# GpSimd-side hold after semaphore waits in the neighbour-gather loop of a fused two-layer graph and expert kernel

A Trainium2 kernel in raw Bass, reviewed for correctness before it was run.

## The reference

~~~python
import numpy as np
import jax
import jax.numpy as jnp
def _softmax(x, axis=-1):
    return jax.nn.softmax(x, axis=axis)
def _gelu(x):
    return jax.nn.gelu(x, approximate=True)
def _silu(x):
    return jax.nn.silu(x)
def _sigmoid(x):
    return jax.nn.sigmoid(x)
def _layernorm(x, axis=-1, eps=1e-05):
    m = jnp.mean(x, axis=axis, keepdims=True)
    v = jnp.var(x, axis=axis, keepdims=True)
    return (x - m) / jnp.sqrt(v + eps)
def _scatter_add(tgt, idx, src, axis=0):
    return tgt.at[idx].add(src)
def _segment_sum(src, seg, n):
    return jax.ops.segment_sum(src, seg, n)
kernel_name = 'mk_adj_ffn_d2_adj_r2_0c82df'
def setup_inputs(seed: int=0):
    np.random.seed(seed)
    _w = jnp.asarray
    def _rec_inputs():
        import jax
        import jax.numpy as jnp
        _gk = jax.random.key(seed)
        x = -0.0005146 + 1 * jax.random.normal(jax.random.fold_in(_gk, 1), (8, 1024, 128), jnp.float32)
        _w = (1.0 + jnp.arange(1024, dtype=jnp.float32)) ** (-0.5)
        _w = _w / _w.mean()
        _pij = jnp.clip(0.00390625 * _w[:, None] * _w[None, :], 0.0, 1.0)
        _a = jax.random.uniform(jax.random.fold_in(_gk, 2), (8, 1024, 1024)) < _pij
        adj = _a.astype(jnp.int32)
        return (x, adj)
    x, adj = _rec_inputs()
    def _L0_gnn_setup():
        import jax, jax.numpy as jnp
        import numpy as np
        B, N, C, OUT, S = (4, 1024, 128, 128, 25)
        DENSITY = 0.008
        key = jax.random.key(seed)
        kA, kX, kW = jax.random.split(key, 3)
        A = jax.random.bernoulli(kA, DENSITY, (B, N, N)).astype(jnp.int32)
        X = jax.random.normal(kX, (B, N, C), dtype=jnp.float32)
        W = jax.random.normal(kW, (2 * C, OUT), dtype=jnp.float32) * np.float32(1.0 / np.sqrt(2 * C))
        b = jnp.zeros((OUT,), dtype=jnp.float32)
        return {'A': A, 'X': X, 'W': W, 'b': b}
    _L0_gnn_all = _L0_gnn_setup()
    _L0_gnn_in = {k: v for k, v in _L0_gnn_all.items() if k in ('W', 'b')}
    del _L0_gnn_all
    def _L0_ffn_setup():
        import jax, jax.numpy as jnp
        import numpy as np
        TOP_K = 2
        key = jax.random.key(seed)
        ks = jax.random.split(key, 4)
        B, L, D, H, E = (8, 2048, 128, 512, 8)
        s = 0.02
        return {'x': jax.random.normal(ks[0], (B, L, D), jnp.float32), 'Wg': jax.random.normal(ks[1], (D, E), jnp.float32) * s, 'bg': jnp.zeros((E,), jnp.float32), 'W1': jax.random.normal(ks[2], (E, D, H), jnp.float32) * s, 'b1': jnp.zeros((E, H), jnp.float32), 'W2': jax.random.normal(ks[3], (E, H, D), jnp.float32) * s, 'b2': jnp.zeros((E, D), jnp.float32)}
    _L0_ffn_all = _L0_ffn_setup()
    _L0_ffn_in = {k: v for k, v in _L0_ffn_all.items() if k in ('Wg', 'bg', 'W1', 'b1', 'W2', 'b2')}
    del _L0_ffn_all
    def _L1_gnn_setup():
        import jax, jax.numpy as jnp
        import numpy as np
        UNITS = 128
        NUM_HEADS = 8
        HEAD_DIM = UNITS // NUM_HEADS
        B, N = (8, 1024)
        key = jax.random.key(seed)
        ks = jax.random.split(key, 7)
        node_features = jax.random.normal(ks[0], (B, N, UNITS), dtype=jnp.float32)
        adjacency_matrix = jax.random.randint(ks[1], (B, N, N), 0, 2, dtype=jnp.int32)
        s = 1.0 / np.sqrt(UNITS)
        Wq = jax.random.normal(ks[2], (UNITS, UNITS), dtype=jnp.float32) * s
        Wk = jax.random.normal(ks[3], (UNITS, UNITS), dtype=jnp.float32) * s
        Wv = jax.random.normal(ks[4], (UNITS, UNITS), dtype=jnp.float32) * s
        Wo = jax.random.normal(ks[5], (UNITS, UNITS), dtype=jnp.float32) * s
        bo = jnp.zeros((UNITS,), dtype=jnp.float32)
        return {'node_features': node_features, 'adjacency_matrix': adjacency_matrix, 'Wq': Wq, 'Wk': Wk, 'Wv': Wv, 'Wo': Wo, 'bo': bo}
    _L1_gnn_all = _L1_gnn_setup()
    _L1_gnn_in = {k: v for k, v in _L1_gnn_all.items() if k in ('Wq', 'Wk', 'Wv', 'Wo', 'bo')}
    del _L1_gnn_all
    def _L1_ffn_setup():
        import jax, jax.numpy as jnp
        import numpy as np
        E, D, H, TOP_K = (6, 128, 128, 2)
        ROUTER_H = D // 2
        key = jax.random.key(seed)
        ks = jax.random.split(key, 12)
        s = 1.0 / np.sqrt(D)
        sh = 1.0 / np.sqrt(H)
        sr = 1.0 / np.sqrt(ROUTER_H)
        return {'features': jax.random.normal(ks[0], (8, 2048, D), dtype=jnp.float32), 'router_w1': jax.random.uniform(ks[1], (D, ROUTER_H), jnp.float32, -s, s), 'router_b1': jnp.zeros((ROUTER_H,), jnp.float32), 'router_w2': jax.random.uniform(ks[2], (ROUTER_H, E), jnp.float32, -sr, sr), 'router_b2': jnp.zeros((E,), jnp.float32), 'expert_w1': jax.random.uniform(ks[3], (E, D, H), jnp.float32, -s, s), 'expert_b1': jnp.zeros((E, H), jnp.float32), 'expert_w2': jax.random.uniform(ks[4], (E, H, H), jnp.float32, -sh, sh), 'expert_b2': jnp.zeros((E, H), jnp.float32), 'expert_w3': jax.random.uniform(ks[5], (E, H, D), jnp.float32, -sh, sh), 'expert_b3': jnp.zeros((E, D), jnp.float32)}
    _L1_ffn_all = _L1_ffn_setup()
    _L1_ffn_in = {k: v for k, v in _L1_ffn_all.items() if k in ('router_w1', 'router_b1', 'router_w2', 'router_b2', 'expert_w1', 'expert_b1', 'expert_w2', 'expert_b2', 'expert_w3', 'expert_b3')}
    del _L1_ffn_all
    return {'x': x, 'adj': adj, 'L0_gnn_W': _L0_gnn_in['W'], 'L0_gnn_b': _L0_gnn_in['b'], 'L0_ffn_Wg': _L0_ffn_in['Wg'], 'L0_ffn_bg': _L0_ffn_in['bg'], 'L0_ffn_W1': _L0_ffn_in['W1'], 'L0_ffn_b1': _L0_ffn_in['b1'], 'L0_ffn_W2': _L0_ffn_in['W2'], 'L0_ffn_b2': _L0_ffn_in['b2'], 'L1_gnn_Wq': _L1_gnn_in['Wq'], 'L1_gnn_Wk': _L1_gnn_in['Wk'], 'L1_gnn_Wv': _L1_gnn_in['Wv'], 'L1_gnn_Wo': _L1_gnn_in['Wo'], 'L1_gnn_bo': _L1_gnn_in['bo'], 'L1_ffn_router_w1': _L1_ffn_in['router_w1'], 'L1_ffn_router_b1': _L1_ffn_in['router_b1'], 'L1_ffn_router_w2': _L1_ffn_in['router_w2'], 'L1_ffn_router_b2': _L1_ffn_in['router_b2'], 'L1_ffn_expert_w1': _L1_ffn_in['expert_w1'], 'L1_ffn_expert_b1': _L1_ffn_in['expert_b1'], 'L1_ffn_expert_w2': _L1_ffn_in['expert_w2'], 'L1_ffn_expert_b2': _L1_ffn_in['expert_b2'], 'L1_ffn_expert_w3': _L1_ffn_in['expert_w3'], 'L1_ffn_expert_b3': _L1_ffn_in['expert_b3']}
def reference(x, adj, L0_gnn_W, L0_gnn_b, L0_ffn_Wg, L0_ffn_bg, L0_ffn_W1, L0_ffn_b1, L0_ffn_W2, L0_ffn_b2, L1_gnn_Wq, L1_gnn_Wk, L1_gnn_Wv, L1_gnn_Wo, L1_gnn_bo, L1_ffn_router_w1, L1_ffn_router_b1, L1_ffn_router_w2, L1_ffn_router_b2, L1_ffn_expert_w1, L1_ffn_expert_b1, L1_ffn_expert_w2, L1_ffn_expert_b2, L1_ffn_expert_w3, L1_ffn_expert_b3):
    import jax
    import jax.numpy as jnp
    def _L0_gnn_ref(A, X, W, b):
        import jax, jax.numpy as jnp
        import numpy as np
        B, N, C, OUT, S = (4, 1024, 128, 128, 25)
        DENSITY = 0.008
        mask = A != 0
        neg_inf = jnp.float32(-jnp.inf)
        pri = -jnp.arange(N, dtype=jnp.float32)
        scores = jnp.where(mask, pri, neg_inf)
        vals, idx = jax.lax.top_k(scores, S)
        valid = vals > neg_inf
        feats = jax.vmap(lambda x, i: x[i])(X, idx)
        feats = jnp.where(valid[..., None], feats, neg_inf)
        agg = feats.max(axis=2)
        degree = mask.sum(axis=-1)
        agg = jnp.where((degree <= S)[..., None], jnp.maximum(agg, 0.0), agg)
        h = jnp.concatenate([X, agg], axis=-1)
        out = jax.nn.relu(jnp.einsum('bnf,fo->bno', h, W) + b)
        return out
    def _L0_ffn_ref(x, Wg, bg, W1, b1, W2, b2):
        import jax, jax.numpy as jnp
        import numpy as np
        TOP_K = 2
        B, L, D = x.shape
        E = W1.shape[0]
        xf = x.reshape(-1, D)
        gate_logits = xf @ Wg + bg
        top_w, top_i = jax.lax.top_k(gate_logits, TOP_K)
        top_w = jax.nn.softmax(top_w, axis=-1)
        w_dense = jnp.sum(jax.nn.one_hot(top_i, E, dtype=xf.dtype) * top_w[..., None], axis=1)
        out = jnp.zeros_like(xf)
        for e in range(E):
            h = jax.nn.gelu(xf @ W1[e] + b1[e], approximate=False)
            out = out + w_dense[:, e:e + 1] * (h @ W2[e] + b2[e])
        return out.reshape(B, L, D)
    def _L1_gnn_ref(node_features, adjacency_matrix, Wq, Wk, Wv, Wo, bo):
        import jax, jax.numpy as jnp
        import numpy as np
        UNITS = 128
        NUM_HEADS = 8
        HEAD_DIM = UNITS // NUM_HEADS
        B, N = (8, 1024)
        b, n, _ = node_features.shape
        h, d = (NUM_HEADS, HEAD_DIM)
        q = (node_features @ Wq).reshape(b, n, h, d).transpose(0, 2, 1, 3)
        k = (node_features @ Wk).reshape(b, n, h, d).transpose(0, 2, 1, 3)
        v = (node_features @ Wv).reshape(b, n, h, d).transpose(0, 2, 1, 3)
        scores = jnp.einsum('bhqd,bhkd->bhqk', q, k) / jnp.sqrt(jnp.float32(d))
        mask = adjacency_matrix[:, None, :, :] > 0
        scores = jnp.where(mask, scores, jnp.float32(-1000000000.0))
        w = jax.nn.softmax(scores, axis=-1)
        ctx = jnp.einsum('bhqk,bhkd->bhqd', w, v)
        ctx = ctx.transpose(0, 2, 1, 3).reshape(b, n, h * d)
        return ctx @ Wo + bo
    def _L1_ffn_ref(features, router_w1, router_b1, router_w2, router_b2, expert_w1, expert_b1, expert_w2, expert_b2, expert_w3, expert_b3):
        import jax, jax.numpy as jnp
        import numpy as np
        E, D, H, TOP_K = (6, 128, 128, 2)
        ROUTER_H = D // 2
        rh = jax.nn.relu(features @ router_w1 + router_b1)
        expert_logits = jax.nn.softmax(rh @ router_w2 + router_b2, axis=-1)
        top_w, top_i = jax.lax.top_k(expert_logits, TOP_K)
        routing_weights = jax.nn.softmax(top_w, axis=-1)
        h1 = jax.nn.relu(jnp.einsum('bsd,edh->bseh', features, expert_w1) + expert_b1)
        h2 = jax.nn.relu(jnp.einsum('bseh,ehf->bsef', h1, expert_w2) + expert_b2)
        expert_out = jnp.einsum('bsef,efo->bseo', h2, expert_w3) + expert_b3
        sel = jnp.take_along_axis(expert_out, top_i[:, :, :, None], axis=2)
        combined = jnp.sum(sel * routing_weights[..., None], axis=2)
        return combined
    x = x + _L0_gnn_ref(adj, _layernorm(x, axis=-1), L0_gnn_W, L0_gnn_b)
    x = x + _L0_ffn_ref(_layernorm(x, axis=-1), L0_ffn_Wg, L0_ffn_bg, L0_ffn_W1, L0_ffn_b1, L0_ffn_W2, L0_ffn_b2)
    x = x + _L1_gnn_ref(_layernorm(x, axis=-1), adj, L1_gnn_Wq, L1_gnn_Wk, L1_gnn_Wv, L1_gnn_Wo, L1_gnn_bo)
    x = x + _L1_ffn_ref(_layernorm(x, axis=-1), L1_ffn_router_w1, L1_ffn_router_b1, L1_ffn_router_w2, L1_ffn_router_b2, L1_ffn_expert_w1, L1_ffn_expert_b1, L1_ffn_expert_w2, L1_ffn_expert_b2, L1_ffn_expert_w3, L1_ffn_expert_b3)
    return x
_drawn_inputs = setup_inputs
def setup_inputs(seed=0):
    import zlib
    import numpy as np
    out = dict(_drawn_inputs(seed))
    spreads = {'L0_gnn_b': (0.0, 0.1),
     'L0_ffn_bg': (0.0, 0.1),
     'L0_ffn_b1': (0.0, 0.433),
     'L0_ffn_b2': (0.0, 0.1),
     'L1_gnn_bo': (0.0, 0.1),
     'L1_ffn_router_b1': (0.0, 0.1),
     'L1_ffn_router_b2': (0.0, 0.276),
     'L1_ffn_expert_b1': (0.0, 0.8),
     'L1_ffn_expert_b2': (0.0, 0.38),
     'L1_ffn_expert_b3': (0.0, 0.1)}
    factors = {}
    for name, (base, spread) in spreads.items():
        noise = np.random.default_rng([zlib.crc32(name.encode()), seed]).standard_normal(out[name].shape)
        drawn = base * np.exp(spread * noise) if base else spread * noise
        out[name] = jnp.asarray(drawn.astype(out[name].dtype))
    for name, factor in factors.items():
        out[name] = (out[name] * factor).astype(out[name].dtype)
    return out
~~~

## The kernel before

This version passed the check below.

Parts that the change does not touch are left out, as marked.

~~~python
from contextlib import ExitStack
import concourse.bass as bass
from concourse import mybir
F32 = mybir.dt.float32
BF16 = mybir.dt.bfloat16
F16 = mybir.dt.float16
U8 = mybir.dt.uint8
I32 = mybir.dt.int32
U32 = mybir.dt.uint32
ALU = mybir.AluOpType
ACT = mybir.ActivationFunctionType
AX = mybir.AxisListType
GRAPHS, NODES, C = 8, 1024, 128
P = 128
TILES = NODES // P
HALF = 512
HTILES = HALF // P
SLOTS = 25
TOP = 32
ROUNDS = TOP // 8
ROWS = NODES + 1
E0, HID0 = 8, 512
HC = HID0 // P
E1, RH = 6, 64
EP = 8
HEADS, D = 8, 16
PARTS = 3
PAIRS = 6
QPART = [0, 1, 0, 1, 2, 0]
KPART = [0, 0, 1, 1, 0, 2]
SROWS = PAIRS * D
GH = 4
BIG = float(2 ** 30)
LOWEST = -3.0e38
EPS = 1e-5
# ... lines 36 to 38 left out
CLASS_SLOTS = (8, 16)
GROUPS = [(qh, g) for qh in range(2) for g in range(2)]
BANKS = {"A": 2, "H": 2, "Y": 2}
COURSE = {
# ... lines 43 to 58 left out
EXPERTS = ("up0", "down0", "u1", "u2", "y1")
LEAD = {"u1": 10.0, "u2": 10.0, "y1": 10.0}
EAGER = {"acc0": 3.0, "acc1": 3.0, "find": 2.0, "pmax": 2.0, "s": 1.2}
# ... lines 62 to 200 left out
EMPTIES = {"acc0": lambda step: ("y0", step[1]), "acc1": lambda step: ("y1", step[1]),
# ... lines 202 to 205 left out
LATER = {"y0", "y1", "av", "ctx", "proj", "lg0", "lg1", "wT", "gnn", "b", "qk", "mT"}
# ... lines 207 to 264 left out
def signals(step):
    k = step[0]
    H = lambda *key: [("H", key, 1)]
    Y = lambda *key: [("Y", key, 1)]
    A = lambda *key: [("A", key, 1)]
# ... lines 270 to 362 left out
    def __init__(self, before, att, unit, near, load):
        self.att, self.unit, self.near, self.load = att, unit, near, load
        self.steps = schedule(att, unit, near, load)
        self.start = dict(before)
        self.place, self.bank, ring = {}, {}, dict(before["ring"])
        count = {}
        for step in self.steps:
            for name, key, much in signals(step):
                if name in BANKS:
                    n = ring.get(name, 0)
                    ring[name] = n + 1
                    self.bank[key] = f"{name}{n % BANKS[name]}"
                    name = "bank"
                    count[self.bank[key]] = count.get(self.bank[key], 0) + 1
                    self.place[name, key] = count[self.bank[key]]
                else:
                    count[name] = count.get(name, 0) + much
                    self.place[name, key] = count[name]
        self.count = count
        self.ring = ring
    def after(self, times):
        if times > 1:
            assert all((self.ring[n] - self.start["ring"].get(n, 0)) % BANKS[n] == 0 for n in self.ring)
        end = {n: self.start.get(n, 0) + times * c for n, c in self.count.items()}
        return {**self.start, **end, "ring": self.ring}
def graph_kernel(nc, x, adj, gW, gb, Wg, bg, W1, b1, W2, b2, Wq, Wk, Wv, Wo, bo,
                 rw1, rb1, rw2, rb2, ew1, eb1, ew2, eb2, ew3, eb3, out):
    ctx = ExitStack()
    with ctx:
        def sb(name, shape, dt=F32):
            return ctx.enter_context(nc.sbuf_tensor(name, shape, dt))
        def sem(name):
            return ctx.enter_context(nc.semaphore(name))
        table = nc.dram_tensor("table", (ROWS, C), F32, kind="Internal").ap()
        parts_dram = nc.dram_tensor("parts_dram", (2, PARTS, P, NODES), BF16, kind="Internal").ap()
        gW_sb = sb("gW_sb", [P, 2, C])
        Wg_sb = sb("Wg_sb", [P, E0])
        W1_sb = sb("W1_sb", [P, E0, HID0])
        W2_sb = sb("W2_sb", [P, E0, HC, C])
        Wat_sb = sb("Wat_sb", [P, 4, C])
        rw1_sb = sb("rw1_sb", [P, RH])
        rw2_sb = sb("rw2_sb", [RH, E1])
        ew_sb = sb("ew_sb", [P, 3, E1, C])
        gb_b = sb("gb_b", [P, C])
        bo_b = sb("bo_b", [P, C])
        bg_b = sb("bg_b", [P, E0])
        rb2_b = sb("rb2_b", [P, E1])
        bias_T = sb("bias_T", [P, P])
        EB1, EB2, RB1 = E0 * HC, E0 * HC + E1, E0 * HC + 2 * E1
        bias_diag = sb("bias_diag", [2 * TILES * EP, HTILES, C])
        ident = sb("ident", [P, P])
        identb = sb("identb", [P, P], BF16)
        countdown = sb("countdown", [P, NODES], F16)
        eidx = sb("eidx", [P, TILES, EP])
        ones = sb("ones", [P, 1])
        less = sb("less", [P, 2])
        pool_pad = sb("pool_pad", [1, 4])
        dve_pad = sb("dve_pad", [1, 4])
        xn0 = sb("xn0", [P, TILES, C])
        adj_sb = sb("adj_sb", [P, NODES], I32)
        score = sb("score", [P, NODES], F16)
        edges = sb("edges", [P, NODES], U8)
        degree = sb("degree", [P, 1])
        excess = sb("excess", [P, 2])
        above = sb("above", [1, 2])
        above_sum = sb("above_sum", [1, 1])
        degree_class = sb("degree_class", [1, TILES], I32)
        top = sb("top", [P, 2, TOP])
        slot_idx = sb("slot_idx", [P, TILES, SLOTS], U32)
        floor = sb("floor", [P, TILES])
        keeps = [sb(f"keep{i}", [P, TILES]) for i in range(3)]
        G = sb("G", [P, 2, SLOTS, C])
        agg = sb("agg", [P, TILES, C])
        res_b = sb("res_b", [P, TILES, C])
        res_n = sb("res_n", [P, TILES, C])
        res_f = sb("res_f", [P, TILES, C])
        xn = sb("xn", [P, TILES, C])
        XT = sb("XT", [P, NODES])
        XT2 = sb("XT2", [P, NODES])
        XB = sb("XB", [P, NODES])
        sts = [sb(f"st{i}", [P, TILES, 6]) for i in range(2)]
        mvs = [sb(f"mv{i}", [P, TILES, 2]) for i in range(2)]
        sds = [sb(f"sd{i}", [P, TILES]) for i in range(2)]
        sqs = [sb(f"sq{i}", [P, TILES]) for i in range(2)]
        rstd = sb("rstd", [P, TILES])
        lg = sb("lg", [P, TILES, EP])
        ex = sb("ex", [P, TILES, EP])
        pr_sb = sb("pr_sb", [P, TILES, EP])
        best = sb("best", [P, TILES, EP])
        besti = sb("besti", [P, TILES, EP], U32)
        bestf = sb("bestf", [P, TILES, EP])
        dlt = sb("dlt", [P, TILES])
        ed = sb("ed", [P, TILES])
        w1st = sb("w1st", [P, TILES])
        w2nd = sb("w2nd", [P, TILES])
        pick = sb("pick", [P, 2, TILES, EP])
        wts = [sb(f"wts{i}", [P, P // EP, EP]) for i in range(2)]
        WT = sb("WT", [2 * TILES * EP, P])
        tmp = sb("tmp", [P, HALF])
        bias_rows = tmp[:, 0:P]
        zrows = tmp[0:1, P:2 * P]
        HB = sb("HB", [P, 2, HC, HALF])
        adjm = sb("adjm", [P, NODES], I32)
        drop = sb("drop", [P, TILES])
        mask = sb("mask", [P, TILES, NODES], BF16)
        QS = sb("QS", [P, HEADS, NODES], BF16)
        KS = sb("KS", [P, HEADS, NODES], BF16)
        VS = sb("VS", [P, TILES, HEADS * (D + 1) + 32 - (D + 1)])
        VH = VS[:, :, 0:HEADS * (D + 1)].rearrange("p t (h e) -> p t h e", e=D + 1)
        parts = sb("parts", [P, PARTS, NODES], BF16)
        MX = sb("MX", [P, HEADS, TILES])
        mrest = sb("mrest", [P, HEADS * TILES])
        mparts = sb("mparts", [P, PARTS, P], BF16)
        mT = sb("mT", [P, PARTS, P], BF16)
        rden = sb("rden", [P, HTILES, GH])
        XF = mask[:, TILES - 2:TILES, :].rearrange("p a n -> p (a n)").bitcast(F32)
        parts_words = parts[:, :, :].rearrange("p k n -> p (k n)").bitcast(F32)
        XQ = parts_words[:, 0:NODES].rearrange("p (t c) -> p t c", c=C)
        HE = parts_words.rearrange("p (k n) -> p k n", n=HALF)
        rest = tmp
        CT = tmp
        junk = tmp[:, :].bitcast(BF16)
        ctxT = XT2[:, 0:HALF]
        ctxn = XT2[:, HALF:NODES].rearrange("p (t c) -> p t c", c=C)
        ring_banks = {
            "A": [ctx.enter_context(nc.psum_tensor(f"PA{i}", [P, NODES], F32)) for i in range(2)],
            "H": [ctx.enter_context(nc.psum_tensor(f"PH{i}", [P, HALF], F32)) for i in range(2)],
            "Y": [ctx.enter_context(nc.psum_tensor(f"PY{i}", [P, HALF], F32)) for i in range(2)],
        }
        full = {f"{n}{i}": sem(f"psum_{n}{i}_full") for n, r in ring_banks.items() for i in range(len(r))}
        free = {f"{n}{i}": sem(f"psum_{n}{i}_free") for n, r in ring_banks.items() for i in range(len(r))}
        s_w = sem("weights_loaded")
        s_const = sem("constants_made")
        s_ident = sem("identity_zeroed")
        s_made = sem("vector_constants_made")
        s_btp = sem("bias_transposed")
        s_bt = sem("bias_columns_copied")
        S = {name: sem(words) for name, words in {
            "var": "variance_ready", "sq": "deviation_ready", "xn0": "normed_input_ready",
            "xn": "normed_ready", "x1": "gnn_done", "xin": "x_loaded",
            "took": "residual_taken", "resx": "residual_loaded", "tab": "table_stored",
            "adj": "adjacency_loaded", "adjf": "adjacency_used",
            "adjm": "mask_adjacency_loaded", "adjmf": "mask_adjacency_used",
            "idx": "slot_indices_ready", "gat0": "neighbours_fetched0", "gat1": "neighbours_fetched1",
            "dg": "degree_excess_ready", "cat": "degree_class_ready", "aggr": "aggregate_ready", "q1": "first_part_ready",
            "parts": "parts_ready", "pd": "parts_stored", "stack0": "stacks_loaded0", "stack1": "stacks_loaded1",
            "dl": "router_input_ready", "ed": "router_exp_ready", "wts": "expert_weights_ready",
            "mp": "max_parts_ready", "ms": "max_rows_stacked", "out": "stored"}.items()}
        state = {n: 1 for n in free} | {"out": 16, "ring": {}}
        passes = []
        for g in range(-3, GRAPHS):
            parts_of = (g >= 0, 0 <= g + 1 < GRAPHS, 0 <= g + 2 < GRAPHS, g + 3 < GRAPHS)
            if g > 0 and all(parts_of):
                continue
            passes.append((g, Pass(state, *parts_of)))
            loops = GRAPHS - 3 if all(parts_of) else 1
            state = passes[-1][1].after(loops)
        def over_passes(eng, body):
            for g, ps in passes:
                if g == 0:
                    with eng.Fori(0, GRAPHS - 3) as b:
                        body(ps, b, b)
                else:
                    body(ps, 0, g)
        def reached(ps, turn, name, key=None):
            here = ps.place[name, key] if key is not None else 0
            return turn * ps.count.get(name, 0) + (ps.start.get(name, 0) + here)
        def at(ps, turn, name, key=None):
            return S[name], reached(ps, turn, name, key)
        def psum(ps, key):
            return ring_banks[ps.bank[key][0]][int(ps.bank[key][1])]
        def ring_place(ps, turn, key):
            name = ps.bank[key]
            return name, turn * ps.count[name] + (ps.start[name] + ps.place["bank", key])
        def is_free(ps, turn, key):
            name, v = ring_place(ps, turn, key)
            return free[name], v - 1
        def is_taken(ps, turn, key):
            name, v = ring_place(ps, turn, key)
            return free[name], v
        def is_full(ps, turn, key):
            name, v = ring_place(ps, turn, key)
            return full[name], v - 1
        def filled(ps, key):
            return full[ps.bank[key]], 1
        def emptied(ps, key):
            return free[ps.bank[key]], 1
        x_v = x.rearrange("b (t p) c -> b p t c", p=P)
        adj_v = adj.rearrange("b (t p) m -> b t p m", p=P)
        out_v = out.rearrange("b (t p) c -> b p t c", p=P)
        parts_v = parts_dram.rearrange("s k (h d) n -> s k d h n", d=D)
        half = [slice(0, HALF), slice(HALF, NODES)]
        htiles = [slice(0, HTILES), slice(HTILES, TILES)]
        block = ctx.enter_context(nc.Block())
        def settled(eng, place):
            name, value = place
            return name, value if isinstance(value, int) else eng.snap(value)
        def held_by(eng, pad, pool=False):
            if pool:
                eng.tensor_tensor(pad[0:1, 0:1], pad[0:1, 1:2], pad[0:1, 2:3], ALU.add)
                eng.drain()
            else:
                eng.memset(pad[0:1, 0:1], 0.0)
        loads = [
            (gW_sb[:, :, :], gW.rearrange("(k p) c -> p k c", p=P)), (Wg_sb[:, :], Wg),
            (W1_sb[:, :, :], W1.rearrange("e p h -> p e h")),
            (W2_sb[:, :, :, :], W2.rearrange("e (k p) c -> p e k c", p=P)),
            (Wat_sb[:, 0, :], Wq), (Wat_sb[:, 1, :], Wk), (Wat_sb[:, 2, :], Wv), (Wat_sb[:, 3, :], Wo),
            (rw1_sb[:, :], rw1), (rw2_sb[:, :], rw2),
            (ew_sb[:, 0, :, :], ew1.rearrange("e p h -> p e h")),
            (ew_sb[:, 1, :, :], ew2.rearrange("e p h -> p e h")),
            (ew_sb[:, 2, :, :], ew3.rearrange("e p h -> p e h")),
            (gb_b[:, :], gb.partition_broadcast(P)), (bo_b[:, :], bo.partition_broadcast(P)),
            (bg_b[:, :], bg.partition_broadcast(P)), (rb2_b[:, :], rb2.partition_broadcast(P)),
        ]
        late_loads = [
            (bias_rows[0:E0 * HC, :], b1.rearrange("e (k p) -> (e k) p", p=P)),
            (bias_rows[EB1:EB1 + E1, :], eb1), (bias_rows[EB2:EB2 + E1, :], eb2),
            (bias_rows[RB1:RB1 + 1, 0:RH], rb1.rearrange("(a n) -> a n", a=1)),
        ]
        for t in range(TILES):
            late_loads.append((bias_diag[t * EP:t * EP + E0, t % HTILES, :], b2))
            late_loads.append((bias_diag[(TILES + t) * EP:(TILES + t) * EP + E1, t % HTILES, :], eb3))
        N_LOADS = 16 * (len(loads) + len(late_loads))
        N_CONST = 6
        @block.sync
        def _(sp):
            sp.wait_ge(s_const, N_CONST)
            sp.dma_start(table[NODES:ROWS, :], zrows).then_inc(S["out"], 16)
            def body(ps, turn, b):
                for step in ps.steps:
                    kind = step[0]
                    if kind == "load_x":
                        if ps.near:
                            sp.wait_ge(*is_taken(ps, turn, ("xn", 1)))
                        sp.dma_start(xn0[:, :, :], x_v[b + 3, :, :, :]).then_inc(S["xin"], 16)
                    elif kind == "load_w":
                        for dst, src in loads + late_loads:
                            sp.dma_start(dst, src).then_inc(s_w, 16)
                    elif kind == "load_res":
                        if ps.unit:
                            sp.wait_ge(*at(ps, turn, "took", ("take",)))
                        sp.dma_start(res_n[:, :, :], x_v[b + 2, :, :, :]).then_inc(S["resx"], 16)
                    elif kind == "store_x":
                        sp.wait_ge(*at(ps, turn, "xn0", ("ln", 0)))
                        sp.dma_start(table[0:NODES, :].rearrange("(t p) c -> p t c", p=P),
                                     xn0[:, :, :]).then_inc(S["tab"], 16)
                    elif kind == "load_adj":
                        t = step[1]
                        sp.wait_ge(*at(ps, turn, "adjf", ("find", t - 1) if t >= 1 else None))
                        sp.dma_start(adj_sb[:, :], adj_v[b + 3, t, :, :]).then_inc(S["adj"], 16)
                    elif kind == "load_mask":
                        t = step[1]
                        sp.wait_ge(*at(ps, turn, "adjmf", ("mask", t - 1) if t >= 1 else None))
                        sp.dma_start(adjm[:, :], adj_v[b + 1, t, :, :]).then_inc(S["adjm"], 16)
                    elif kind == "sp":
                        i = step[1]
                        sp.wait_ge(*at(ps, turn, "parts", step))
                        sp.dma_start(parts_dram[i, :, :, :].rearrange("k p n -> p k n"),
                                     parts[:, :, :]).then_inc(S["pd"], 16)
                    elif kind == "stack":
                        g = step[1]
                        stored = settled(sp, at(ps, turn, "pd", ("sp", 1)))
                        if ps.att:
                            seen = settled(sp, is_taken(ps, turn, ("st", 1, g, TILES - 1, 1)))
                            sp.wait_ge(*seen)
                        sp.wait_ge(*stored)
                        mine = slice(g * GH, (g + 1) * GH)
                        for i, (stack, which) in enumerate(((QS, QPART), (KS, KPART))):
                            for j, k in enumerate(which):
                                sp.dma_start(stack[D * j:D * j + D, mine, :],
                                             parts_v[i, k, :, mine, :]).then_inc(S[f"stack{g}"], 16)
                    elif kind == "mc":
                        sp.wait_ge(*is_taken(ps, turn, ("mT", 1)))
                        for k in range(PARTS):
                            sp.dma_start(QS[SROWS + k:SROWS + k + 1, :, :].rearrange("o h n -> o (h n)"),
                                         mT[0:HEADS * TILES, k, :]).then_inc(S["ms"], 16)
                    elif kind == "store":
                        sp.wait_ge(*is_taken(ps, turn, ("y1", N1 - 1)))
                        sp.dma_start(out_v[b, :, :, :], res_f[:, :, :]).then_inc(S["out"], 16)
            over_passes(sp, body)
            sp.wait_ge(S["out"], 16 * GRAPHS + 16)
        @block.gpsimd
        def _(pool):
            pool.memset(ident[:, :], 0.0).then_inc(s_ident, 1)
            pool.memset(identb[:, :], 0.0).then_inc(s_ident, 1)
            pool.memset(pool_pad[:, :], 0.0).then_inc(s_ident, 1)
            pool.memset(tmp[:, 0:2 * P], 0.0).then_inc(s_const, 1)
            pool.memset(bias_diag[:, :, :], 0.0).then_inc(s_const, 1)
            pool.iota(countdown[:, :], pattern=[[-1, NODES]], base=NODES, channel_multiplier=0,
                      allow_small_or_imprecise_dtypes=True).then_inc(s_const, 1)
            pool.iota(eidx[:, :, :], pattern=[[0, TILES], [1, EP]], base=0, channel_multiplier=0,
                      allow_small_or_imprecise_dtypes=True).then_inc(s_const, 1)
            pool.wait_ge(s_ident, 3)
            for m in (ident, identb):
                pool.affine_select(out=m[:, :], in_=m[:, :], compare_op=ALU.not_equal, fill=1.0,
                                   base=0, pattern=[[-1, P]], channel_multiplier=1).then_inc(s_const, 1)
            pool.wait_ge(s_const, N_CONST)
            pool.wait_ge(S["out"], 16)
            def body(ps, turn, b):
                if ps.load:
                    pool.wait_ge(*at(ps, turn, "tab", ("store_x",)))
                    for t in range(TILES):
                        pool.wait_ge(*at(ps, turn, "idx", ("find", t)))
                        held_by(pool, pool_pad, True)
                        if t >= 2:
                            pool.wait_ge(*at(ps, turn, "aggr", ("pmax", t - 2)))
                            held_by(pool, pool_pad, True)
                        def fetch(s, times=1):
                            pool.indirect_dma_start(
                                G[:, t % 2, s, :], None, table,
                                bass.IndirectOffsetOnAxis(slot_idx[:, t, s:s + 1], axis=0),
                                bounds_check=ROWS - 1, oob_is_err=False).then_inc(S[f"gat{t % 2}"], 16 * times)
                        few, some = CLASS_SLOTS
                        which = pool.value_load(degree_class[0:1, t:t + 1], min_val=0, max_val=2)
                        for s in range(few - 2):
                            fetch(s)
                        with pool.If(which < 1):
                            fetch(few - 2, (SLOTS - few + 2) // 2)
                            fetch(few - 1, (SLOTS - few + 3) // 2)
                        with pool.If(which > 0):
                            for s in range(few - 2, some - 1):
                                fetch(s)
                            with pool.If(which < 2):
                                fetch(some - 1, SLOTS - some + 1)
                            with pool.If(which > 1):
                                for s in range(some - 1, SLOTS):
                                    fetch(s)
            over_passes(pool, body)
        @block.vector
        def _(dve):
            def settle(ins):
                dve.drain()
                return ins
            def moments(ps, turn, i):
                if i == 0:
                    dve.wait_ge(*at(ps, turn, "xin", ("load_x",)))
                src, own = (xn0, res_n, res_b, res_f)[i], (1, 0, 0, 1)[i]
                for t in range(TILES):
                    dve.bn_stats(sts[own][:, t, :], src[:, t, :])
                dve.drain()
                for t in range(TILES):
                    dve.bn_aggr(mvs[own][:, t, :], sts[own][:, t, :])
                dve.drain()
                settle(dve.tensor_scalar(sds[own][:, :], mvs[own][:, :, 1], EPS, None, ALU.add).then_inc(S["var"], 1))
            def norm(ps, turn, step):
                i = step[1]
                src, dst = ((xn0, xn0), (res_n, xn), (res_b, xn), (res_f, xn))[i]
                own = (1, 0, 0, 1)[i]
                if i == 3 and ps.near:
                    dve.wait_ge(*is_taken(ps, turn, ("t0", 1)))
                    held_by(dve, dve_pad)
                elif i in (1, 3) and ps.unit:
                    dve.wait_ge(*is_taken(ps, turn, ("tq", 1)))
                    held_by(dve, dve_pad)
                dve.wait_ge(*at(ps, turn, "sq", ("sq", i)))
                settle(dve.reciprocal(rstd[:, :], sqs[own][:, :]))
                for t in range(TILES):
                    ins = dve.tensor_scalar(dst[:, t, :], src[:, t, :], mvs[own][:, t, 0:1], rstd[:, t:t + 1],
                                            ALU.subtract, ALU.mult)
                if i == 2:
                    dve.drain()
                    for t in range(TILES):
                        ins = dve.tensor_scalar(XQ[:, t, :], xn[:, t, :], keeps[0][:, t:t + 1], None, ALU.mult)
                ins.then_inc(S["xn0" if i == 0 else "xn"], 1)
                dve.drain()
            def find(ps, turn, t):
                tp = top[:, t % 2, :]
                few, some = CLASS_SLOTS
                dve.wait_ge(*at(ps, turn, "cat", ("class", t)))
                held_by(dve, dve_pad[:, 2:3])
                which = dve.value_load(degree_class[0:1, t:t + 1], min_val=0, max_val=2)
                dve.wait_ge(*at(ps, turn, "adj", ("load_adj", t)))
                dve.scalar_tensor_tensor(out=score[:, :], in0=adj_sb[:, :], scalar=0,
                                         in1=countdown[:, :], op0=ALU.not_equal,
                                         op1=ALU.mult).then_inc(S["adjf"], 1)
                settle(dve.memset(tp[:, few:TOP], 0.0))
                settle(dve.max(tp[:, 0:few], score[:, :]))
                with dve.If(which > 0):
                    settle(dve.match_replace(score[:, :], tp[:, 0:few], score[:, :], 0.0))
                    settle(dve.max(tp[:, few:some], score[:, :]))
                    with dve.If(which > 1):
                        for r in range(some // 8, ROUNDS):
                            settle(dve.match_replace(score[:, :], tp[:, 8 * r - 8:8 * r], score[:, :], 0.0))
                            settle(dve.max(tp[:, 8 * r:8 * r + 8], score[:, :]))
                dve.tensor_scalar(slot_idx[:, t, :], tp[:, 0:SLOTS], -1.0, float(NODES),
                                  ALU.mult, ALU.add).then_inc(S["idx"], 1)
                dve.tensor_scalar(keeps[2][:, t:t + 1], tp[:, 0:1], 0.0, None, ALU.is_gt)
                settle(dve.tensor_scalar(floor[:, t:t + 1], tp[:, SLOTS:SLOTS + 1], 0.0, LOWEST,
                                         ALU.is_gt, ALU.mult))
            def pool_max(ps, turn, t):
                few, some = CLASS_SLOTS
                dve.wait_ge(*at(ps, turn, f"gat{t % 2}", ("pmax", t)))
                held_by(dve, dve_pad[:, 2:3])
                which = dve.value_load(degree_class[0:1, t:t + 1], min_val=0, max_val=2)
                g = G[:, t % 2, :, :]
                def most(slots):
                    even = slots - slots % 2
                    while even > (4 if slots % 2 else 2) and even % 2 == 0:
                        even //= 2
                        settle(dve.tensor_tensor(g[:, 0:even, :], g[:, 0:even, :], g[:, even:2 * even, :], ALU.max))
# ... lines 764 to 1335 left out
_INS = ['x', 'adj', 'L0_gnn_W', 'L0_gnn_b', 'L0_ffn_Wg', 'L0_ffn_bg', 'L0_ffn_W1', 'L0_ffn_b1', 'L0_ffn_W2',
# ... lines 1337 to 1339 left out
def kernel(**inputs):
# ... lines 1341 to 1345 left out
    for name in _INS:
        a = np.ascontiguousarray(inputs[name])
        arrays[f"in_{name}"] = a
        args.append(nc.dram_tensor(f"in_{name}", a.shape, mybir.dt.from_np(a.dtype), kind="ExternalInput").ap())
    out = nc.dram_tensor("out_x", (GRAPHS, NODES, C), F32, kind="ExternalOutput").ap()
# ... lines 1351 to 1354 left out
~~~

## The change

The GpSimd queue waits for the slot indices of a tile and for its gather buffer to be released. It then loads the tile's degree class and issues the indirect row gathers. `held_by` gives each such wait a tiny engine instruction on a scratch pad to sit on, before register arithmetic or a `value_load` follows. This version makes the GpSimd form a single `tensor_tensor` on `pool_pad`, as light as the `memset` form on VectorE, so descriptor work for the gathers starts sooner.

~~~diff
--- before.py
+++ after.py
@@ -559,9 +559,8 @@
             return name, value if isinstance(value, int) else eng.snap(value)
         def held_by(eng, pad, pool=False):
             if pool:
                 eng.tensor_tensor(pad[0:1, 0:1], pad[0:1, 1:2], pad[0:1, 2:3], ALU.add)
-                eng.drain()
             else:
                 eng.memset(pad[0:1, 0:1], 0.0)
         loads = [
             (gW_sb[:, :, :], gW.rearrange("(k p) c -> p k c", p=P)), (Wg_sb[:, :], Wg),
~~~

## The check

The check is the build for the chip, then a run in the instruction-level simulator with its race detector on. The run must end, and the outputs must be finite and agree with the reference within bounds. The ways it can end:

A. it passes
B. a data race: two accesses to the same memory (SBUF, PSUM or DRAM) that nothing orders, a PSUM bank conflict among them
C. a semaphore race: a wait that different increments can meet, or an increment or clear that is not ordered with a wait and can change what the wait sees
D. deadlock or hang: instructions wait on each other for ever, whether the build finds the cycle, the simulator stops, or the run times out
E. NaN or inf turns up in an output or on the way
F. wrong values: finite, but they differ from the reference by more than the check allows
G. a read of memory that was never written or still holds another tile's data, or an access out of bounds
H. the build refuses the kernel: no space, an operand or instruction that the hardware rules do not allow, or a check of the builder such as low-precision accumulation
I. the chip stops the program with an error

## The review, before the run

Only `held_by(pool, pool_pad, True)` changes. It is called once per tile after `pool.wait_ge(*at(ps, turn, "idx", ("find", t)))`. It is called again, for t >= 2, after the wait on `aggr`. One pass that loads makes 8 + 6 = 14 calls.

**Semaphore counts.** `drain` carried no increment, and `tensor_tensor` carries none. The thresholds of `idx`, `aggr`, `gat0` and `gat1` are unchanged. The `times` weights also still balance. Class 0 issues 6 fetches, then weights 9 and 10, which makes 25. Class 1 issues 15, then 10, which makes 25. Class 2 issues 25 single fetches. No new semaphore race or deadlock appears.

**Operands and initial contents.** `pool_pad` is zeroed in full, and `pool.wait_ge(s_ident, 3)` covers that memset. Columns 1 and 2 are read and never written again, so no NaN and no read-after-write arises on the inputs. Shapes and dtypes are untouched, so the build has nothing new to refuse.

**slot_idx and degree_class.** DVE writes `slot_idx` and increments `idx`; Pool waits on `idx` before its hold. `find` itself waited on `cat`, so `degree_class` is ordered transitively. The remaining question is whether `value_load` and the gathers still come after a wait that now sits on an undrained engine instruction. The DVE path uses the same form in `find`: wait on `cat`, then `memset`, then `value_load`, with no drain. That version passed, which suggests the wait still holds back what follows. The DVE path issues no DMA after its hold, though, so it does not fully prove the Pool case.

**G buffers.** `G[:, t % 2]` is overwritten by the gathers of tile t after `aggr` reports `pmax` of t-2. The wait is still there. With the drain, the queue stood still until the instruction carrying it had finished; without it, only program order on Pool separates wait and gather.

**pool_pad column 0.** This is the place that deserves the least trust. Every call writes the same word: `pad[0:1, 0:1]`. In the earlier version a drain finished each write before the next.

Now t = 0 writes it, t = 1 writes it, and t = 2 writes it twice with only `wait_ge` on `aggr` between. None of these has a `then_inc`, so no wait can name their completion. No later Pool compute instruction in the loop has one that could stand in for theirs. The `idx` and `aggr` increments come from DVE work that depends on other instructions, not on the pad write. No explicit drain is left in the Pool stream shown.

The Trainium skill's page "GPSIMD Engine Reference" states that consecutive Pool instructions are not a barrier: completion gates what waits on the instruction's semaphore and does not hold back the next one. The stale-read hazard given there is across cores. Here both writes fall in partition 0, which one core owns, so on silicon the order is probably kept and the value is a harmless 0. A race detector that asks for a drain or a semaphore between overlapping writes of one engine would still report a write-after-write.

The surrounding code leans towards such strictness. DVE steps drain after nearly every write through `settle`. The DVE holds use separate pad words, `dve_pad` and `dve_pad[:, 2:3]`. The visible DVE steps that use a hold also drain after it, before that word is written again. The GpSimd form had its own drain, with no other visible reason than this word or the DMA ordering.

**Numerics.** The pad is never used as data. If order holds, all outputs equal those of the earlier version.

The doubt left is whether same-engine overlapping writes count as unordered. If they do not, and the hold still orders the gathers, the version passes.

A 0.40, B 0.52, C 0.02, D 0.01, E 0.01, F 0.01, G 0.01, H 0.01, I 0.01

Forecast: B.

## The result

The version failed with a data race.

~~~text
RaceCondition: Single-core race (core 0)
WRITE(pool_pad) without proper synchronization with prior op WRITE(pool_pad) which is Pool instruction #15, but this WRITE is only synchronized with Pool instructions through #14.
Prior Instruction I-563 :  PL TensorTensor wait:S[slot_indices_ready]>=1 out=[dt.float32@pool_pad_set:[[4, 1], [1, 1]]] in=[dt.float32@pool_pad_set+1:[[4, 1], [1, 1]], dt.float32@pool_pad_set+2:[[4, 1], [1, 1]]] op=AluOpType.add 
Current Instruction I-674 :  PL TensorTensor wait:S[slot_indices_ready]>=2 out=[dt.float32@pool_pad_set:[[4, 1], [1, 1]]] in=[dt.float32@pool_pad_set+1:[[4, 1], [1, 1]], dt.float32@pool_pad_set+2:[[4, 1], [1, 1]]] op=AluOpType.add 
~~~

## The repair

A later version passed the same check. Against the failing version:

~~~diff
--- before.py
+++ after.py
@@ -657,22 +657,20 @@
                 pool.affine_select(out=m[:, :], in_=m[:, :], compare_op=ALU.not_equal, fill=1.0,
                                    base=0, pattern=[[-1, P]], channel_multiplier=1).then_inc(s_const, 1)
             pool.wait_ge(s_const, N_CONST)
             pool.wait_ge(S["out"], 16)
             def body(ps, turn, b):
                 if ps.load:
                     pool.wait_ge(*at(ps, turn, "tab", ("store_x",)))
                     for t in range(TILES):
                         pool.wait_ge(*at(ps, turn, "idx", ("find", t)))
-                        held_by(pool, pool_pad, True)
                         if t >= 2:
                             pool.wait_ge(*at(ps, turn, "aggr", ("pmax", t - 2)))
-                            held_by(pool, pool_pad, True)
                         def fetch(s, times=1):
                             pool.indirect_dma_start(
                                 G[:, t % 2, s, :], None, table,
                                 bass.IndirectOffsetOnAxis(slot_idx[:, t, s:s + 1], axis=0),
                                 bounds_check=ROWS - 1, oob_is_err=False).then_inc(S[f"gat{t % 2}"], 16 * times)
                         few, some = CLASS_SLOTS
                         which = pool.value_load(degree_class[0:1, t:t + 1], min_val=0, max_val=2)
                         for s in range(few - 2):
                             fetch(s)
~~~

## Why

The fault is the removal of `eng.drain()` from the GpSimd branch of `held_by`. What remains is `eng.tensor_tensor(pad[0:1, 0:1], pad[0:1, 1:2], pad[0:1, 2:3], ALU.add)`. Every call writes the same word, column 0 of `pool_pad`, and carries no `then_inc`. No later Pool compute instruction in the loop carries one either, so no semaphore wait here can name the completion of that write.

**Order of events.** In the first pass with `ps.load`, `state` holds no entry for `idx`, so its count starts from 0. `find` raises `idx` by 1 each time.
- Trip t = 0 waits on `idx` and calls `held_by` once. The `t >= 2` branch is not entered. This is the prior instruction, `wait:S[slot_indices_ready]>=1`.
- Trip t = 1 also calls it once. This is the current instruction, `wait:S[slot_indices_ready]>=2`.

The two are consecutive writers of the pad. Between them on Pool lie only the `value_load`, the `If` branches and the gathers of trip 0. No drain is left, and nothing shown waits on an event that depends on the first add having finished.

The second add does wait, but on an increment made by DVE near the end of `find`. In the lines shown, `find` waits on `cat` and `adj`, and neither is raised by the pad write. Gather completions raise `gat0` or `gat1`, and the pad add raises neither. So the detector's knowledge of Pool stops just before the first add: "only synchronized with Pool instructions through #14", where the add is #15.

The pad's first write, the memset in the setup, is not part of this. It increments `s_ident`, and `pool.wait_ge(s_ident, 3)` covers it.

In the earlier version each add was followed by a drain, which waits for the engine to go idle. The next add therefore found its predecessor finished, and that version passed. The two runs differ in this one line.

**The repair.** It deletes both calls `held_by(pool, pool_pad, True)`, the one after the wait on `idx` and the one after the wait on `aggr`. The first deletion alone removes the reported pair. The second removes the further writes from t = 2 on, where two adds per trip would meet the same word. No run of a version with only one call deleted is shown.

This cures the race and does not hide it, because the unordered writes no longer exist. In program order the data that matters still comes after its waits. Both `wait_ge` lines stay, and `value_load`, the reads of `slot_idx` and the writes of `G` follow them on the Pool queue. The passing run shows that the detector accepts this order without a holding instruction. It also shows that the scratch add was not needed for the check.

The diff has no other change. In the lines shown, `pool_pad` and the `pool` branch of `held_by` are left without use, which does no harm; the increment of the pad's memset still counts towards `pool.wait_ge(s_ident, 3)`. Putting the drain back is another cure, and the version before the change is its run.

**Not settled.** The message does not say how the tool numbers Pool instructions, so #14 and #15 cannot be tied to counted source lines. The tool reports one pair only; whether later pairs would be reported in the same way is not shown. The runs do not show what either version costs in time.

## On a chip

To the pad writes, probably only the checker objects. By the code, both adds write 0 + 0 to one word that is never used as data, and by the Trainium skill's page "GPSIMD Engine Reference" partition 0 belongs to a single Q7 core, so either order leaves the same bytes. Nothing shown ran on a chip, so whether the undrained hold, or no hold, keeps the `value_load` and the gathers behind their waits there is not shown.

## The review in hindsight

The review was right, and named the word and the cause. The deciding step was to follow `pad[0:1, 0:1]` over the trips and note: "None of these has a `then_inc`, so no wait can name their completion." This holds here because no later Pool compute instruction in the loop carries an increment either, and no drain is left.

One flaw is real. The review left 0.40 for a pass because it was unsure "whether same-engine overlapping writes count as unordered". The setup on the same queue spoke to that. Pool zeroes `ident` and `identb` and then issues `pool.wait_ge(s_ident, 3)` before its own `affine_select` touches them, a semaphore wait between two Pool instructions. The review used this line only to show that the pad is initialised. Read as evidence of what the kernel treats as ordered on one engine, together with the `settle` calls it did cite, it would have justified a firmer forecast.

## What to carry to other kernels

When a drain is removed, list every word that the instructions before it read or write, and ask what now separates each access from the next access to that word, on the same engine too. A wait on another engine's semaphore does not order an engine's own earlier write if that write carries no increment and no other event follows from its completion. Scratch words written only to hold a queue count like any other memory for the race detector, even when the value never changes. If the holding instruction is not needed, removing it with its drain is cleaner than keeping it undrained; the repaired run shows that it was not needed for the check, not that it is not needed on a chip.
